# Attention: the q/k transposes move from the probability-transpose PSUM bank to the projection bank, with a new slot schedule and new waits

A Trainium2 kernel in raw Bass, reviewed for correctness before it was run.

## The reference

~~~python
import numpy as np
import jax
import jax.numpy as jnp
def _softmax(x, axis=-1):
    return jax.nn.softmax(x, axis=axis)
def _gelu(x):
    return jax.nn.gelu(x, approximate=True)
def _silu(x):
    return jax.nn.silu(x)
def _sigmoid(x):
    return jax.nn.sigmoid(x)
def _layernorm(x, axis=-1, eps=1e-05):
    m = jnp.mean(x, axis=axis, keepdims=True)
    v = jnp.var(x, axis=axis, keepdims=True)
    return (x - m) / jnp.sqrt(v + eps)
def _scatter_add(tgt, idx, src, axis=0):
    return tgt.at[idx].add(src)
def _segment_sum(src, seg, n):
    return jax.ops.segment_sum(src, seg, n)
kernel_name = 'mk_prb_d1_jaxref_r4_7d77a6'
def setup_inputs(seed: int=0):
    np.random.seed(seed)
    _w = jnp.asarray
    def _L0_attn_setup():
        import jax, jax.numpy as jnp
        import numpy as np
        HEADS = 16
        DIM_HEAD = 64
        ROT_DIM = 32
        SCALE = DIM_HEAD ** (-0.5)
        def _rope(x):
            n = x.shape[2]
            inv_freq = 1.0 / 10000.0 ** (jnp.arange(0, ROT_DIM, 2, dtype=jnp.float32) / ROT_DIM)
            ang = jnp.arange(n, dtype=jnp.float32)[:, None] * inv_freq[None, :]
            cos, sin = (jnp.cos(ang), jnp.sin(ang))
            x_rot, x_pass = (x[..., :ROT_DIM], x[..., ROT_DIM:])
            x1 = x_rot[..., 0::2]
            x2 = x_rot[..., 1::2]
            y1 = x1 * cos - x2 * sin
            y2 = x2 * cos + x1 * sin
            y = jnp.stack([y1, y2], axis=-1).reshape(x_rot.shape)
            return jnp.concatenate([y, x_pass], axis=-1)
        key = jax.random.key(seed)
        ks = jax.random.split(key, 5)
        b, n, d = (4, 512, 256)
        inner = HEADS * DIM_HEAD
        return {'queries': jax.random.normal(ks[0], (b, n, d), jnp.float32), 'Wq': jax.random.normal(ks[1], (d, inner), jnp.float32) * d ** (-0.5), 'Wkv': jax.random.normal(ks[2], (d, 2 * inner), jnp.float32) * d ** (-0.5), 'Wout': jax.random.normal(ks[3], (inner, d), jnp.float32) * inner ** (-0.5), 'bout': jnp.zeros((d,), jnp.float32)}
    _L0_attn_in = _L0_attn_setup()
    def _L0_ffn_setup():
        import jax, jax.numpy as jnp
        import numpy as np
        BLOCK = 16
        _GRID = jnp.array([0.0, 0.5, 1.0, 1.5, 2.0, 3.0, 4.0, 6.0], dtype=jnp.float32)
        _MID = jnp.array([0.25, 0.75, 1.25, 1.75, 2.5, 3.5, 5.0], dtype=jnp.float32)
        def fp4_quant_dequant(x):
            shape = x.shape
            xb = x.reshape(shape[:-1] + (shape[-1] // BLOCK, BLOCK))
            scale = jnp.max(jnp.abs(xb), axis=-1, keepdims=True) / 6.0
            scale = jnp.maximum(scale, jnp.float32(1e-12))
            xn = xb / scale
            idx = jnp.searchsorted(_MID, jnp.abs(xn))
            q = _GRID[idx] * jnp.sign(xn) * scale
            return q.reshape(shape)
        def fp4_linear(x, w):
            xq = fp4_quant_dequant(x)
            wq = fp4_quant_dequant(w)
            return jnp.einsum('bsk,nk->bsn', xq, wq)
        key = jax.random.key(seed)
        k1, k2, k3, k4 = jax.random.split(key, 4)
        H, I = (256, 704)
        x = jax.random.normal(k1, (4, 1024, H), dtype=jnp.float32)
        w_gate = jax.random.normal(k2, (I, H), dtype=jnp.float32) * 0.02
        w_up = jax.random.normal(k3, (I, H), dtype=jnp.float32) * 0.02
        w_down = jax.random.normal(k4, (H, I), dtype=jnp.float32) * 0.02
        return {'x': x, 'w_gate': w_gate, 'w_up': w_up, 'w_down': w_down}
    _L0_ffn_in = _L0_ffn_setup()
    _d = {'L0_attn_queries': _L0_attn_in['queries'], 'L0_attn_Wq': _L0_attn_in['Wq'], 'L0_attn_Wkv': _L0_attn_in['Wkv'], 'L0_attn_Wout': _L0_attn_in['Wout'], 'L0_attn_bout': _L0_attn_in['bout'], 'L0_ffn_w_gate': _L0_ffn_in['w_gate'], 'L0_ffn_w_up': _L0_ffn_in['w_up'], 'L0_ffn_w_down': _L0_ffn_in['w_down']}
    _x0 = _d['L0_attn_queries']
    _d['L0_attn_queries'] = jax.random.normal(jax.random.fold_in(jax.random.key(seed), 1), (4, 1024, 256), dtype=_x0.dtype)
    del _x0
    return _d
def reference(L0_attn_queries, L0_attn_Wq, L0_attn_Wkv, L0_attn_Wout, L0_attn_bout, L0_ffn_w_gate, L0_ffn_w_up, L0_ffn_w_down):
    def _L0_attn_ref(queries, Wq, Wkv, Wout, bout):
        import jax, jax.numpy as jnp
        import numpy as np
        HEADS = 16
        DIM_HEAD = 64
        ROT_DIM = 32
        SCALE = DIM_HEAD ** (-0.5)
        def _rope(x):
            n = x.shape[2]
            inv_freq = 1.0 / 10000.0 ** (jnp.arange(0, ROT_DIM, 2, dtype=jnp.float32) / ROT_DIM)
            ang = jnp.arange(n, dtype=jnp.float32)[:, None] * inv_freq[None, :]
            cos, sin = (jnp.cos(ang), jnp.sin(ang))
            x_rot, x_pass = (x[..., :ROT_DIM], x[..., ROT_DIM:])
            x1 = x_rot[..., 0::2]
            x2 = x_rot[..., 1::2]
            y1 = x1 * cos - x2 * sin
            y2 = x2 * cos + x1 * sin
            y = jnp.stack([y1, y2], axis=-1).reshape(x_rot.shape)
            return jnp.concatenate([y, x_pass], axis=-1)
        b, n, _ = queries.shape
        q = queries @ Wq
        kv = queries @ Wkv
        k, v = jnp.split(kv, 2, axis=-1)
        split_heads = lambda t: t.reshape(b, n, HEADS, DIM_HEAD).transpose(0, 2, 1, 3)
        q, k, v = (split_heads(q), split_heads(k), split_heads(v))
        q, k = (_rope(q), _rope(k))
        sim = jnp.einsum('bhid,bhjd->bhij', q, k) * SCALE
        attn = jax.nn.softmax(sim, axis=-1)
        out = jnp.einsum('bhij,bhjd->bhid', attn, v)
        out = out.transpose(0, 2, 1, 3).reshape(b, n, HEADS * DIM_HEAD)
        return out @ Wout + bout
    def _L0_ffn_ref(x, w_gate, w_up, w_down):
        import jax, jax.numpy as jnp
        import numpy as np
        BLOCK = 16
        _GRID = jnp.array([0.0, 0.5, 1.0, 1.5, 2.0, 3.0, 4.0, 6.0], dtype=jnp.float32)
        _MID = jnp.array([0.25, 0.75, 1.25, 1.75, 2.5, 3.5, 5.0], dtype=jnp.float32)
        def fp4_quant_dequant(x):
            shape = x.shape
            xb = x.reshape(shape[:-1] + (shape[-1] // BLOCK, BLOCK))
            scale = jnp.max(jnp.abs(xb), axis=-1, keepdims=True) / 6.0
            scale = jnp.maximum(scale, jnp.float32(1e-12))
            xn = xb / scale
            idx = jnp.searchsorted(_MID, jnp.abs(xn))
            q = _GRID[idx] * jnp.sign(xn) * scale
            return q.reshape(shape)
        def fp4_linear(x, w):
            xq = fp4_quant_dequant(x)
            wq = fp4_quant_dequant(w)
            return jnp.einsum('bsk,nk->bsn', xq, wq)
        gate = fp4_linear(x, w_gate)
        y = fp4_linear(x, w_up)
        h = jax.nn.silu(gate) * y
        return fp4_linear(h, w_down)
    x = L0_attn_queries
    xn = _layernorm(x, axis=-1)
    x = x + _L0_attn_ref(xn, L0_attn_Wq, L0_attn_Wkv, L0_attn_Wout, L0_attn_bout) + _L0_ffn_ref(xn, L0_ffn_w_gate, L0_ffn_w_up, L0_ffn_w_down)
    return x
_drawn_inputs = setup_inputs
def setup_inputs(seed=0):
    import zlib
    import numpy as np
    out = dict(_drawn_inputs(seed))
    spreads = {'L0_attn_bout': (0.0, 0.1)}
    factors = {}
    for name, (base, spread) in spreads.items():
        noise = np.random.default_rng([zlib.crc32(name.encode()), seed]).standard_normal(out[name].shape)
        drawn = base * np.exp(spread * noise) if base else spread * noise
        out[name] = jnp.asarray(drawn.astype(out[name].dtype))
    for name, factor in factors.items():
        out[name] = (out[name] * factor).astype(out[name].dtype)
    return out
~~~

## The kernel before

This version passed the check below.

Parts that the change does not touch are left out, as marked.

~~~python
from contextlib import ExitStack
import numpy as np
import concourse.bass as bass
from concourse import mybir
F32 = mybir.dt.float32
F32R = mybir.dt.float32r
I32 = mybir.dt.int32
ALU = mybir.AluOpType
ACT = mybir.ActivationFunctionType
AX = mybir.AxisListType
P = 128
BATCH, SEQ, D = 4, 1024, 256
HEADS, DH, ROT = 16, 64, 32
INNER = HEADS * DH
FF = 704
BLOCK16 = 16
TOK = BATCH * SEQ
TILES = TOK // P
DC = D // P
FT = -(-FF // P)
FPAD = FT * P
FH = FF // 2
PAIRS = INNER // P
STEPS = BATCH * PAIRS
QT = SEQ // P
WP = 3 * P
GRP = 4
GCOL = GRP * P
SCALE = DH ** -0.5
EPS = 1e-5
EXPONENT = 0x7F800000
ROUND_AT = 1.5 * 2.0 ** 22
TIE_DOWN = 1.0 + 2.0 ** -21
HI, LO = 0, 1
PARTS = ((HI, HI), (LO, HI), (HI, LO))
class Chain:
    def __init__(self, eng, sem):
        self.eng, self.sem, self.base, self.n = eng, sem, 0, 0
    def turn(self, base):
        self.base, self.n = base, 0
    def mark(self, ins):
# ... lines 42 to 71 left out
QUANT_OPS = 9
def weights_part(nc, sb, psum, sem, io, kept):
# ... lines 74 to 103 left out
    with nc.Block() as block:
# ... lines 105 to 139 left out
        def _(dve):
# ... lines 141 to 147 left out
            for n, (kind, w, c) in enumerate(units):
                dve.wait_ge(high_out, n + 1)
                for src, dst in outputs(n, kind, w, c):
                    last = nc.vector.tensor_tensor(dst[LO], src, dst[HI].bitcast(F32), ALU.subtract)
                last.then_inc(low_out, 1)
            for pr in range(PAIRS):
                u = pr % 2
# ... lines 155 to 182 left out
        def _(act):
            for n, (kind, w, c) in enumerate(units):
                act.wait_ge(turned, n + 1)
                for src, dst in outputs(n, kind, w, c):
                    last = nc.scalar.activation(dst[HI], src, ACT.Copy)
                last.then_inc(high_out, 1)
            for pr in range(PAIRS):
                u = pr % 2
                act.wait_ge(wp_loaded[u], 16 * (pr // 2 + 1))
                if pr >= 2:
                    act.wait_ge(wp_stored[u], 16 * (pr // 2))
                nc.scalar.activation(wp_hl[:, u, HI, :], wp_in[:, u, :], ACT.Copy).then_inc(wp_high, 1)
            act.wait_ge(var_ready, 1)
            nc.scalar.activation(ln[4][:, :], ln[3][:, :], ACT.Sqrt).then_inc(sd_ready, 1)
        @block.tensor
        def _(pe):
            pe.wait_ge(tables_in, 48)
            for n, (kind, w, c) in enumerate(units):
                pe.wait_ge(quantised, w + 1 if kind == "gu" else 3)
                if n >= 2:
                    pe.wait_ge(low_out, n - 1)
                dst = ps[n % 2]
                if kind == "gu":
                    for t in range(FT):
                        last = nc.tensor.transpose(dst[:, t * P:(t + 1) * P],
                                                   wq8[:, w, t * D + c * P:t * D + (c + 1) * P], ident[:, :])
                else:
                    for j in range(c, min(c + 4, FT)):
                        for o in range(DC):
                            at = (j - c) * D + o * P
                            last = nc.tensor.transpose(dst[:, at:at + P],
                                                       wd8[:, o * FPAD + j * P:o * FPAD + (j + 1) * P], ident[:, :])
                last.then_inc(turned, 1)
def ffn_part(nc, sb, psum, sem, io, kept):
    NG = TILES // GRP
# ... lines 218 to 221 left out
    amax = sb("famax", [P, GRP * D // BLOCK16], F32)
    scale = sb("fscale", [P, GRP * D // BLOCK16], F32)
    inv = sb("finv", [P, GRP * D // BLOCK16], F32)
    tmp = (amax, scale, inv, y, m)
    xnT = sb("xnT", [P, GRP, 2, DC, P], F32R)
    xqT = sb("xqT", [P, GRP, 2, DC, P], F32R)
# ... lines 228 to 232 left out
    res = sb("res", [P, 2, D], F32)
    turn = psum("turn", [P, 2 * 512], F32)
    gate_ps = psum("gate_ps", [P, 2, 512], F32)
    up_ps = psum("up_ps", [P, 2, 512], F32)
# ... lines 237 to 247 left out
    PREP, TILE = GRP + QUANT_OPS, QUANT_OPS
    with nc.Block() as block:
        @block.vector
        def _(dve):
            chain = Chain(dve, chain_s)
            def prepare(g):
                if not (type(g) is int and g == 0):
                    dve.wait_ge(x_turned, GRP * g)
                for t in range(GRP):
                    at = g * GRP + t
                    chain.mark(nc.vector.tensor_scalar(
                        xn[:, t * D:(t + 1) * D], x_all[:, bass.ds(at * D, D)], mean[:, bass.ds(at, 1)],
                        rstd[:, bass.ds(at, 1)], ALU.subtract, ALU.mult))
                chain.wait()
                block_scales(nc, chain, xn[:, :], tmp)
                round_blocks(nc, chain, xn[:, :], xq[:, :], tmp).then_inc(group_ready, 1)
            def group(g, last):
                for t in range(GRP):
                    dve.wait_ge(x_high, g * GRP + t + 1)
                    for to, c0 in ((xnT, 0), (xqT, 2 * P)):
                        ins = nc.vector.tensor_tensor(
                            to[:, t, LO, :, :], turn[:, (t % 2) * 512 + c0:(t % 2) * 512 + c0 + 2 * P].rearrange("p (c n) -> p c n", c=DC),
                            to[:, t, HI, :, :].bitcast(F32), ALU.subtract)
                    ins.then_inc(x_low, 1)
                if not last:
                    prepare(g + 1)
                def low_h(t):
                    dve.wait_ge(h_high, g * GRP + t + 1)
                    nc.vector.tensor_tensor(hT[:, LO, :, :], turn[:, 0:FPAD].rearrange("p (c n) -> p c n", c=FT),
                                            hT[:, HI, :, :].bitcast(F32), ALU.subtract).then_inc(h_low, 1)
                def add_rest(t):
                    dve.wait_ge(down_done, g * GRP + t + 1)
                    dve.wait_ge(bias_added, g + 1)
                    if not (type(g) is int and g * GRP + t < 2):
                        dve.wait_ge(res_stored[t % 2], 16 * (g * 2 + t // 2))
                    nc.vector.tensor_tensor(res[:, t % 2, :], down_ps[:, 0:D], xb[:, t * D:(t + 1) * D],
                                            ALU.add).then_inc(res_ready, 1)
                for t in range(GRP):
                    n = g * GRP + t
                    dve.wait_ge(silu_done, n + 1)
                    nc.vector.tensor_tensor(h[:, :].rearrange("p (a n) -> p a n", a=2),
                                            sg[:, :].rearrange("p (a n) -> p a n", a=2),
                                            up_ps[:, :, 0:FH], ALU.mult).then_inc(h_done, 1)
# ... lines 291 to 300 left out
            per = PREP + GRP * TILE
            nc.vector.memset(hq[:, FF:FPAD], 0.0).then_inc(pad_zero, 1)
            prepare(0)
            group(0, False)
            with dve.Fori(1, NG - 1) as g:
                chain.turn(PREP + g * per)
                group(g, False)
                assert chain.n == per
            chain.turn(PREP + (NG - 1) * per)
            group(NG - 1, True)
        @block.gpsimd
# ... lines 312 to 321 left out
        def _(act):
            def group(g, first):
                for t in range(GRP):
                    n = g * GRP + t
                    act.wait_ge(x_turned, n + 1)
                    if t == 0 and not first:
                        act.wait_ge(xn_stored, 16 * g)
                    for to, c0 in ((xnT, 0), (xqT, 2 * P)):
                        ins = nc.scalar.activation(
                            to[:, t, HI, :, :], turn[:, (t % 2) * 512 + c0:(t % 2) * 512 + c0 + 2 * P].rearrange("p (c n) -> p c n", c=DC),
                            ACT.Copy)
                    ins.then_inc(x_high, 1)
                for t in range(GRP):
                    n = g * GRP + t
                    act.wait_ge(gate_up, n + 1)
                    if not (first and t == 0):
                        act.wait_ge(h_done, n)
                    nc.scalar.activation(sg[:, :].rearrange("p (a n) -> p a n", a=2), gate_ps[:, :, 0:FH],
                                         ACT.Silu).then_inc(silu_done, 1)
                    act.wait_ge(h_turned, n + 1)
                    nc.scalar.activation(hT[:, HI, :, :], turn[:, 0:FPAD].rearrange("p (c n) -> p c n", c=FT),
                                         ACT.Copy).then_inc(h_high, 1)
            group(0, True)
            with act.Fori(1, NG) as g:
                group(g, False)
        @block.tensor
        def _(pe):
            pe.wait_ge(pad_zero, 1)
            def group(g, first):
# ... lines 351 to 353 left out
                for t in range(GRP):
# ... lines 355 to 357 left out
                    for i, src in enumerate((xn, xq)):
                        for c in range(DC):
                            ins = nc.tensor.transpose(turn[:, at + (DC * i + c) * P:at + (DC * i + c + 1) * P],
                                                      src[:, t * D + c * P:t * D + (c + 1) * P], ident[:, :])
                    ins.then_inc(x_turned, 1)
                def gate_and_up(t):
                    n = g * GRP + t
                    if t == 0:
                        pe.wait_ge(x_low, g * GRP + GRP)
                    if not (first and t == 0):
                        pe.wait_ge(h_done, n)
                    for w, ps in enumerate((gate_ps, up_ps)):
                        for a in range(2):
                            k = 0
                            for xs, ws in PARTS:
                                for c in range(DC):
                                    ins = nc.tensor.matmul(ps[:, a, 0:FH], xqT[:, t, xs, c, :],
                                                           wgT[:, ws, c, w, a * FH:(a + 1) * FH],
                                                           start=k == 0, stop=k == 3 * DC - 1)
# ... lines 377 to 379 left out
                for t in range(GRP):
# ... lines 381 to 383 left out
                    pe.wait_ge(hq_ready, n + 1)
                    if not (first and t == 0):
                        pe.wait_ge(h_low, n)
                    for j in range(FT):
                        ins = nc.tensor.transpose(turn[:, j * P:(j + 1) * P], hq[:, j * P:(j + 1) * P], ident[:, :])
                    ins.then_inc(h_turned, 1)
                    pe.wait_ge(h_low, n + 1)
                    if not (first and t == 0):
                        pe.wait_ge(res_ready, n)
                    k = 0
                    for hs, ws in PARTS:
                        for j in range(FT):
                            ins = nc.tensor.matmul(down_ps[:, 0:D], hT[:, hs, j, :], wdT[:, ws, j * D:(j + 1) * D],
                                                   start=k == 0, stop=k == 3 * FT - 1)
                            k += 1
# ... lines 399 to 418 left out
def attention_part(nc, sb, psum, sem, io, kept):
    ident, rope = kept["ident"], kept["rope"]
    xT = sb("xT", [P, QT, 2, DC, P], F32R)
    w = [sb(f"w{i}", [P, 2, DC, WP], F32R) for i in range(2)]
    q_hl = [sb(f"q_hl{i}", [P, 2, SEQ], F32R) for i in range(2)]
    k_hi = [sb(f"k_hi{i}", [P, 2, SEQ], F32R) for i in range(2)]
    k_lo = [sb(f"k_lo{i}", [P, 2, SEQ], F32R) for i in range(2)]
    v_hl = [sb(f"v_hl{i}", [P, QT, 2, 2, DH], F32R) for i in range(2)]
    prob = [sb(f"prob{i}", [P, SEQ], F32) for i in range(2)]
    pT = [sb(f"pT{i}", [P, 2, QT, GCOL], F32R) for i in range(2)]
    ab = sb("ab", [P, 2, 4, 2, ROT], F32)
    yrot = sb("yrot", [P, 2, 4, 2, DH], F32)
    neg_max = sb("neg_max", [P, 2], F32)
    sums = sb("sums", [P, 2 * GRP], F32)
    inv_sum = sb("inv_sum", [P, 2 * GRP], F32)
    lowsum = sb("lowsum", [DH, GCOL], F32)
    o_raw = sb("o_raw", [P, 2, GCOL], F32)
    inv_row = sb("inv_row", [P, 2, GCOL], F32)
    o_norm = sb("o_norm", [P, 2, GCOL], F32)
    s_ps = [psum(f"s_ps{i}", [P, 2, 512], F32) for i in range(2)]
    t_ps = [psum(f"t_ps{i}", [P, 512], F32) for i in range(2)]
    o_ps = psum("o_ps", [P, 512], F32)
    a_ps = psum("a_ps", [P, 512], F32)
    x_loaded = [sem(f"x_loaded{t}") for t in range(QT)]
    w_loaded = [sem(f"w_loaded{i}") for i in range(2)]
    scored, max_done, exp_done = sem("scored"), sem("max_done"), sem("exp_done")
    turned, high_out, low_out = sem("p_turned"), sem("p_high_out"), sem("p_low_out")
    pv_done, low_moved, o_added, normed = sem("pv_done"), sem("low_moved"), sem("o_added"), sem("normed")
    inv_done, inv_stored = sem("inv_done"), sem("inv_stored")
    inv_spread = [sem(f"inv_spread{i}") for i in range(2)]
    o_stored = [sem(f"o_stored{i}") for i in range(2)]
    projected, products, rotated, passed = sem("projected"), sem("products"), sem("rotated"), sem("passed")
    v_high, v_low = sem("v_high"), sem("v_low")
    qk_turned, qk_high, qk_low = sem("qk_turned"), sem("qk_high"), sem("qk_low")
    PROJECT = {11 * t // 7: t for t in range(QT)}
    TURN = {slot + 1: t for slot, t in PROJECT.items()}
    SPLIT = {slot + 1: t for slot, t in TURN.items()}
    assert max(SPLIT) < 2 * QT - 2
    def group_of(first, gg, back):
        return not first or gg >= back
    def steps(eng, half_step):
        half_step(0, 0, True, False)
        half_step(1, 1, False, False)
        with eng.Fori(1, STEPS // 2 - 1) as n:
            half_step(n * 2, 0, False, False)
            half_step(n * 2 + 1, 1, False, False)
        half_step(STEPS - 2, 0, False, False)
        half_step(STEPS - 1, 1, False, True)
    def q_view(ap):
        return ap[:, 0:2 * P].rearrange("p (c n) -> p c n", c=2)
    def k_view(ap):
        return ap[:, 2 * P:4 * P].rearrange("p (c n) -> p c n", c=2)
    with nc.Block() as block:
        @block.tensor
        def _(pe):
            def project(s, a, t):
                pe.wait_ge(x_loaded[t], 16 * (s + 1))
                pe.wait_ge(w_loaded[a], 8 * (s - a) + 16)
                if not (type(s) is int and s == 0 and t == 0):
                    pe.wait_ge(v_low, s * QT + t)
                k = 0
                for xs, ws in PARTS:
                    for c in range(DC):
                        ins = nc.tensor.matmul(a_ps[:, 0:WP], xT[:, t, xs, c, :], w[a][:, ws, c, :],
                                               start=k == 0, stop=k == 3 * DC - 1)
                        k += 1
                ins.then_inc(projected, 1)
            def turn(s, a, t):
                pe.wait_ge(rotated, s * QT + t + 1)
                pe.wait_ge(passed, s * QT + t + 1)
                for c in range(4):
                    ins = nc.tensor.transpose(t_ps[0][:, c * P:(c + 1) * P],
                                              yrot[:, t % 2, c, :, :].rearrange("p k d -> p (k d)"), ident[:, :])
                ins.then_inc(qk_turned, 1)
            def scores(a, i, at):
                for half in range(2):
                    for n, k in enumerate((k_hi[a], k_lo[a])):
                        ins = nc.tensor.matmul(s_ps[at % 2][:, half, :], q_hl[a][:, i // QT, (i % QT) * P:(i % QT + 1) * P],
                                               k[:, i // QT, half * 512:(half + 1) * 512], start=n == 0, stop=n == 1)
                ins.then_inc(scored, 1)
            def values(first_step, s, gg, j, va, head, buf):
                if j == 0:
                    pe.wait_ge(low_out, 32 * s + 8 * gg)
                    if group_of(first_step, gg, 2):
                        pe.wait_ge(o_added, 4 * s + gg - 1)
                for kt in (2 * j, 2 * j + 1):
                    for part in (HI, LO):
                        ins = nc.tensor.matmul(o_ps[:, :], v_hl[va][:, kt, head, :, :].rearrange("p h d -> p (h d)"),
                                               pT[buf][:, part, kt, :], start=kt == 0 and part == HI,
                                               stop=kt == QT - 1 and part == LO)
                ins.then_inc(pv_done, 1)
            def half_step(s, a, first, last):
                for i in range(2 * QT):
                    pe.wait_ge(exp_done, 16 * s + i + 1)
                    if i < 2 * QT - 2:
                        scores(a, i + 2, i)
                    elif not last:
                        if i == 2 * QT - 2:
                            pe.wait_ge(qk_low, (s + 2) * QT)
                        scores(1 - a, i + 2 - 2 * QT, i)
                    for half in range(2):
                        if half == 0 and i in SPLIT and not last:
                            pe.wait_ge(qk_low, (s + 1) * QT + SPLIT[i] + 1)
                        if not (first and i == 0):
                            pe.wait_ge(low_out, 32 * s + 2 * i + half - 1)
                        for k in range(4):
                            kt = 4 * half + k
                            ins = nc.tensor.transpose(t_ps[half][:, k * P:(k + 1) * P],
                                                      prob[i % 2][:, kt * P:(kt + 1) * P], ident[:, :])
                        ins.then_inc(turned, 1)
                    if i in PROJECT and not last:
                        project(s + 1, 1 - a, PROJECT[i])
                    gg, j = divmod(i, GRP)
                    if group_of(first, gg, 1):
                        va, head = (a, (gg - 1) // 2) if gg else (1 - a, 1)
                        values(first, s, gg, j, va, head, (gg + 1) % 2)
                    if i in TURN and not last:
                        pe.wait_ge(low_out, 32 * s + 2 * i + 1)
                        turn(s + 1, 1 - a, TURN[i])
            for t in range(QT):
                project(0, 0, t)
                if t:
                    pe.wait_ge(qk_low, t)
                turn(0, 0, t)
            pe.wait_ge(qk_low, QT)
            scores(0, 0, 0)
            scores(0, 1, 1)
            steps(pe, half_step)
            for j in range(GRP):
                values(False, STEPS, 0, j, 1, 1, 1)
        @block.scalar
        def _(act):
            def split_v(s, a, t, first):
                act.wait_ge(projected, s * QT + t + 1)
                plain = a_ps[:, 0:4 * DH].rearrange("p (c k n) -> p c k n", c=4, k=1)[:, :, :, ROT:DH]
                nc.scalar.activation(yrot[:, t % 2, :, :, ROT:DH], plain.to_broadcast([P, 4, 2, DH - ROT]),
                                     ACT.Copy).then_inc(passed, 1)
                if not first:
                    act.wait_ge(pv_done, 16 * (s - 1) + t // 2 - 3)
                nc.scalar.activation(v_hl[a][:, t, :, HI, :], a_ps[:, 2 * P:3 * P].rearrange("p (c n) -> p c n", c=2),
                                     ACT.Copy).then_inc(v_high, 1)
            def split_qk(s, a, t):
                act.wait_ge(qk_turned, s * QT + t + 1)
                nc.scalar.activation(q_hl[a][:, :, t * P:(t + 1) * P], q_view(t_ps[0]), ACT.Copy, scale=SCALE)
                nc.scalar.activation(k_hi[a][:, :, t * P:(t + 1) * P], k_view(t_ps[0]), ACT.Copy).then_inc(qk_high, 1)
            def exponent(n, i):
                act.wait_ge(max_done, n)
                nc.scalar.activation(prob[i % 2][:, :], s_ps[i % 2][:, :, :].rearrange("p a n -> p (a n)"), ACT.Exp,
                                     bias=neg_max[:, i % 2:i % 2 + 1],
                                     accum_out=sums[:, i % 8:i % 8 + 1]).then_inc(exp_done, 1)
            def move_low(groups):
                act.wait_ge(pv_done, groups * GRP)
                nc.scalar.activation(lowsum[:, :], o_ps[DH:P, :], ACT.Copy).then_inc(low_moved, 1)
            def half_step(s, a, first, last):
                for i in range(2 * QT):
                    gg, j = divmod(i, GRP)
                    if i in SPLIT and not last:
                        split_qk(s + 1, 1 - a, SPLIT[i])
                    if j == 0 and group_of(first, gg, 2):
                        move_low(4 * s + gg - 1)
                    if not (last and i == 2 * QT - 1):
                        exponent(16 * s + i + 2, i + 1)
                    for half in range(2):
                        act.wait_ge(turned, 32 * s + 2 * i + half + 1)
                        nc.scalar.activation(pT[gg % 2][:, HI, 4 * half:4 * half + 4, j * P:(j + 1) * P],
                                             t_ps[half][:, :].rearrange("p (k n) -> p k n", k=4),
                                             ACT.Copy).then_inc(high_out, 1)
                    if i in PROJECT and not last:
                        split_v(s + 1, 1 - a, PROJECT[i], first)
            for t in range(QT):
                split_v(0, 0, t, True)
                split_qk(0, 0, t)
            exponent(1, 0)
            steps(act, half_step)
            move_low(4 * STEPS - 1)
            move_low(4 * STEPS)
        @block.vector
        def _(dve):
            def rotate(s, a, t):
                dve.wait_ge(v_high, s * QT + t + 1)
                cs = rope[:, t * 2 * ROT:(t + 1) * 2 * ROT].rearrange("p (k c n) -> p k c n", k=1, c=2)
                src = a_ps[:, 0:4 * DH].rearrange("p (c k n) -> p c k n", c=4, k=1)
                nc.vector.tensor_tensor(ab[:, t % 2, :, :, :], src[:, :, :, 0:ROT].to_broadcast([P, 4, 2, ROT]),
                                        cs.to_broadcast([P, 4, 2, ROT]), ALU.mult).then_inc(products, 1)
                nc.vector.tensor_tensor(v_hl[a][:, t, :, LO, :], a_ps[:, 2 * P:3 * P].rearrange("p (c n) -> p c n", c=2),
                                        v_hl[a][:, t, :, HI, :].bitcast(F32), ALU.subtract).then_inc(v_low, 1)
            def split_qk(s, a, t):
                dve.wait_ge(qk_high, s * QT + t + 1)
                q = q_hl[a][DH:P, :, t * P:(t + 1) * P]
                nc.vector.scalar_tensor_tensor(out=q, in0=q_view(t_ps[0])[DH:P], scalar=SCALE, in1=q.bitcast(F32),
                                               op0=ALU.mult, op1=ALU.subtract)
                nc.vector.tensor_tensor(k_lo[a][:, :, t * P:(t + 1) * P], k_view(t_ps[0]),
                                        k_hi[a][:, :, t * P:(t + 1) * P].bitcast(F32), ALU.subtract).then_inc(qk_low, 1)
            def maximum(n, i):
                dve.wait_ge(scored, n)
                nc.vector.tensor_reduce(neg_max[:, i % 2:i % 2 + 1], s_ps[i % 2][:, :, :], axis=AX.XY, op=ALU.max,
                                        negate=True).then_inc(max_done, 1)
            def add_low(groups, head, buf, free):
                dve.wait_ge(low_moved, groups)
                if free:
                    dve.wait_ge(normed, groups - 2)
                nc.vector.tensor_tensor(o_raw[head * DH:(head + 1) * DH, buf, :], o_ps[0:DH, :], lowsum[:, :],
                                        ALU.add).then_inc(o_added, 1)
            def invert(groups, buf, free):
                dve.wait_ge(exp_done, GRP * groups)
                if free:
                    dve.wait_ge(normed, groups - 2)
                nc.vector.reciprocal(inv_sum[:, buf * GRP:(buf + 1) * GRP],
                                     sums[:, buf * GRP:(buf + 1) * GRP]).then_inc(inv_done, 1)
            def half_step(s, a, first, last):
                for i in range(2 * QT):
                    gg, j = divmod(i, GRP)
                    if i in SPLIT and not last:
                        split_qk(s + 1, 1 - a, SPLIT[i])
                    if j == 0:
                        if group_of(first, gg, 2):
                            add_low(4 * s + gg - 1, (gg // 2 + 1) % 2, gg % 2, group_of(first, gg, 4))
                        if group_of(first, gg, 1):
                            invert(4 * s + gg, (gg + 1) % 2, group_of(first, gg, 3))
                    if not (last and i >= 2 * QT - 2):
                        maximum(16 * s + i + 3, i)
                    for half in range(2):
                        dve.wait_ge(high_out, 32 * s + 2 * i + half + 1)
                        to = pT[gg % 2][:, :, 4 * half:4 * half + 4, j * P:(j + 1) * P]
                        nc.vector.tensor_tensor(to[:, LO], t_ps[half][:, :].rearrange("p (k n) -> p k n", k=4),
                                                to[:, HI].bitcast(F32), ALU.subtract).then_inc(low_out, 1)
                    if i in PROJECT and not last:
                        rotate(s + 1, 1 - a, PROJECT[i])
            for t in range(QT):
                rotate(0, 0, t)
                split_qk(0, 0, t)
            maximum(1, 0)
            maximum(2, 1)
            steps(dve, half_step)
            add_low(4 * STEPS - 1, 1, 0, True)
            invert(4 * STEPS, 1, True)
            add_low(4 * STEPS, 1, 1, True)
        @block.gpsimd
        def _(pool):
            def add_products(s, t):
                pool.wait_ge(products, s * QT + t + 1)
                pairs = ab[:, t % 2, :, :, :].rearrange("p c k (j e) -> p c k j e", e=2)
                out = yrot[:, t % 2, :, :, 0:ROT].rearrange("p c k (j e) -> p c k j e", e=2)
                for e in range(2):
                    cos, sin = pairs[:, :, 0:1, :, e], pairs[:, :, 1:2, :, 1 - e]
                    twice = [P, 4, 2, ROT // 2]
                    ins = nc.gpsimd.tensor_tensor(out[:, :, :, :, e], cos.to_broadcast(twice), sin.to_broadcast(twice), ALU.add)
                ins.then_inc(rotated, 1)
                pool.wait_ge(rotated, s * QT + t + 1)
            def normalise(groups, head, buf, loads, free):
                pool.wait_ge(o_added, groups)
                pool.wait_ge(inv_spread[buf], 16 * loads)
                if free:
                    pool.wait_ge(o_stored[buf], 16 * (loads - 1))
                rows = slice(head * DH, (head + 1) * DH)
                nc.gpsimd.tensor_tensor(o_norm[rows, buf, :], o_raw[rows, buf, :], inv_row[rows, buf, :],
                                        ALU.mult).then_inc(normed, 1)
                pool.wait_ge(normed, groups)
            def half_step(s, a, first, last):
                for i in range(2 * QT):
                    gg, j = divmod(i, GRP)
                    if j == 0 and group_of(first, gg, 2):
                        normalise(4 * s + gg - 1, (gg // 2 + 1) % 2, gg % 2, 2 * s + gg // 2, group_of(first, gg, 4))
                    if i in PROJECT and not last:
                        add_products(s + 1, PROJECT[i])
            for t in range(QT):
                add_products(0, t)
# ... lines 686 to 689 left out
        def _(sp):
# ... lines 691 to 696 left out
            def spread(groups, buf, head):
# ... lines 698 to 701 left out
                sp.wait_ge(inv_stored, 16 * groups)
                sp.dma_start(inv_row[head * DH:(head + 1) * DH, buf, :],
                             io["inv_scratch"][buf].partition_broadcast(DH)).then_inc(inv_spread[buf], 16)
            def store(groups, s, head, buf):
                sp.wait_ge(normed, groups)
                sp.dma_start(io["o_scratch"][bass.ds(s, 1), head * DH:(head + 1) * DH, buf * GCOL:(buf + 1) * GCOL].rearrange("s p n -> p (s n)"),
                             o_norm[head * DH:(head + 1) * DH, buf, :]).then_inc(o_stored[buf], 16)
            def half_step(n, a, first, more):
                s = n * 2 + a
# ... lines 711 to 745 left out
def output_part(nc, sb, psum, sem, io, kept):
# ... lines 747 to 757 left out
    stored = [sem(f"stored{i}") for i in range(2)]
    def turns(eng, step):
        for u in range(2):
            step(0, u, True)
# ... lines 762 to 764 left out
    with nc.Block() as block:
# ... lines 766 to 793 left out
        def _(act):
            act.wait_ge(wo_loaded, 16)
            nc.scalar.activation(wo[:, HI, :], wo_in[:, :], ACT.Copy).then_inc(wo_high, 1)
            def step(b, u, first):
                act.wait_ge(o_loaded[u], 16 * (b + 1))
                if not first:
                    act.wait_ge(mult_done, GRP * (b * 2 + u - 1))
                nc.scalar.activation(o_hl[u][:, HI], o_in[u][:, :, :], ACT.Copy).then_inc(o_high, 1)
            turns(act, step)
        @block.vector
        def _(dve):
            dve.wait_ge(wo_high, 1)
            nc.vector.tensor_tensor(wo[:, LO, :], wo_in[:, :], wo[:, HI, :].bitcast(F32), ALU.subtract).then_inc(wo_low, 1)
            def split(n, u):
                dve.wait_ge(o_high, n + 1)
                nc.vector.tensor_tensor(o_hl[u][:, LO], o_in[u][:, :, :], o_hl[u][:, HI].bitcast(F32),
                                        ALU.subtract).then_inc(o_low, 1)
            def sums(b, u, first):
# ... lines 812 to 814 left out
                for t in range(GRP):
                    dve.wait_ge(mult_done, (b * 2 + u) * GRP + t + 1)
                    nc.vector.tensor_tensor(out[u][:, t, :], ps[t][:, 0:D], rest[u][:, t, :], ALU.add).then_inc(out_ready, 1)
            split(0, 0)
            split(1, 1)
# ... lines 820 to 829 left out
            sums(BATCH - 1, 1, False)
        @block.tensor
        def _(pe):
            pe.wait_ge(wo_low, 1)
            def step(b, u, first):
                pe.wait_ge(o_low, b * 2 + u + 1)
                for t in range(GRP):
                    if not (first and u == 0):
                        pe.wait_ge(out_ready, (b * 2 + u - 1) * GRP + t + 1)
                    k = 0
                    for os, ws in PARTS:
                        for c in range(PAIRS):
                            ins = nc.tensor.matmul(ps[t][:, 0:D], o_hl[u][:, os, c, t * P:(t + 1) * P],
                                                   wo[:, ws, c * D:(c + 1) * D], start=k == 0, stop=k == 3 * PAIRS - 1)
                            k += 1
                    ins.then_inc(mult_done, 1)
            turns(pe, step)
def build(nc, io):
    with ExitStack() as whole:
        def keep(name, shape, dt):
            return whole.enter_context(nc.sbuf_tensor(name, shape, dt))
        def sem(name):
            return whole.enter_context(nc.semaphore(name))
# ... lines 853 to 856 left out
        def part(body):
            with ExitStack() as ctx:
                body(nc,
                     lambda name, shape, dt: ctx.enter_context(nc.sbuf_tensor(name, shape, dt)),
                     lambda name, shape, dt: ctx.enter_context(nc.psum_tensor(name, shape, dt)),
                     sem, io, kept)
        with ExitStack() as early:
            def hold(name, shape, dt):
                kept[name] = early.enter_context(nc.sbuf_tensor(name, shape, dt))
# ... lines 866 to 875 left out
def shape_constants():
# ... lines 877 to 880 left out
    table = table.transpose(1, 0, 2).reshape(P, QT * 2 * ROT)
    return np.concatenate([np.eye(P, dtype=np.float32), table.astype(np.float32)], 1)
def kernel(L0_attn_queries, L0_attn_Wq, L0_attn_Wkv, L0_attn_Wout, L0_attn_bout, L0_ffn_w_gate, L0_ffn_w_up, L0_ffn_w_down):
    import concourse.bacc as bacc
    from concourse.bass_utils import run_bass_kernel_spmd
    def by_pair(w):
        return np.asarray(w).reshape(DC, P, PAIRS, P).transpose(2, 1, 0, 3)
    wkv = np.asarray(L0_attn_Wkv)
    w_pairs = np.concatenate([by_pair(L0_attn_Wq), by_pair(wkv[:, :INNER]), by_pair(wkv[:, INNER:])], -1)
# ... lines 890 to 901 left out
    io = {k[len("in_"):]: nc.dram_tensor(k, a.shape, F32, kind="ExternalInput").ap() for k, a in arrays.items()}
    io["out"] = nc.dram_tensor("out", (TILES, P, D), F32, kind="ExternalOutput").ap()
    io["wp_scratch"] = nc.dram_tensor("wp_scratch", (PAIRS, P, 2, DC * WP), F32).ap()
    io["xn_scratch"] = nc.dram_tensor("xn_scratch", (TILES, P, 2 * DC * P), F32).ap()
    io["part_scratch"] = nc.dram_tensor("part_scratch", (TILES, P, D), F32).ap()
    io["o_scratch"] = nc.dram_tensor("o_scratch", (STEPS, P, SEQ), F32).ap()
    io["inv_scratch"] = nc.dram_tensor("inv_scratch", (2, GCOL), F32).ap()
# ... lines 909 to 912 left out
~~~

## The change

The interleaved projection of the next head pair used to borrow `t_ps[0]` for its q/k transposes, which put it in the way of the probability transposes of the current pair. The change lets those transposes share `a_ps` with the projection matmuls, so `t_ps` serves the softmax pipeline alone. A turn now runs two slots after its projection, and its split follows in the same slot, behind the exponent on ScalarE and the maximum on VectorE. Counts from `so_far` tell each projection and each turn how many earlier users of `a_ps` must have finished.

~~~diff
--- before.py
+++ after.py
@@ -450,11 +450,12 @@
     projected, products, rotated, passed = sem("projected"), sem("products"), sem("rotated"), sem("passed")
     v_high, v_low = sem("v_high"), sem("v_low")
     qk_turned, qk_high, qk_low = sem("qk_turned"), sem("qk_high"), sem("qk_low")
     PROJECT = {11 * t // 7: t for t in range(QT)}
-    TURN = {slot + 1: t for slot, t in PROJECT.items()}
-    SPLIT = {slot + 1: t for slot, t in TURN.items()}
-    assert max(SPLIT) < 2 * QT - 2
+    TURN = {slot + 2: t for slot, t in PROJECT.items()}
+    assert max(TURN) < 2 * QT - 2
+    def so_far(slots, i):
+        return sum(slot <= i for slot in slots)
     def group_of(first, gg, back):
         return not first or gg >= back
     def steps(eng, half_step):
         half_step(0, 0, True, False)
@@ -470,25 +471,27 @@
         return ap[:, 2 * P:4 * P].rearrange("p (c n) -> p c n", c=2)
     with nc.Block() as block:
         @block.tensor
         def _(pe):
-            def project(s, a, t):
+            def project(s, a, t, turns):
                 pe.wait_ge(x_loaded[t], 16 * (s + 1))
                 pe.wait_ge(w_loaded[a], 8 * (s - a) + 16)
                 if not (type(s) is int and s == 0 and t == 0):
                     pe.wait_ge(v_low, s * QT + t)
+                    pe.wait_ge(qk_low, s * QT + turns)
                 k = 0
                 for xs, ws in PARTS:
                     for c in range(DC):
                         ins = nc.tensor.matmul(a_ps[:, 0:WP], xT[:, t, xs, c, :], w[a][:, ws, c, :],
                                                start=k == 0, stop=k == 3 * DC - 1)
                         k += 1
                 ins.then_inc(projected, 1)
-            def turn(s, a, t):
+            def turn(s, a, t, projections):
                 pe.wait_ge(rotated, s * QT + t + 1)
                 pe.wait_ge(passed, s * QT + t + 1)
+                pe.wait_ge(v_low, s * QT + projections)
                 for c in range(4):
-                    ins = nc.tensor.transpose(t_ps[0][:, c * P:(c + 1) * P],
+                    ins = nc.tensor.transpose(a_ps[:, c * P:(c + 1) * P],
                                               yrot[:, t % 2, c, :, :].rearrange("p k d -> p (k d)"), ident[:, :])
                 ins.then_inc(qk_turned, 1)
             def scores(a, i, at):
                 for half in range(2):
@@ -515,32 +518,27 @@
                     elif not last:
                         if i == 2 * QT - 2:
                             pe.wait_ge(qk_low, (s + 2) * QT)
                         scores(1 - a, i + 2 - 2 * QT, i)
+                    if i in TURN and not last:
+                        turn(s + 1, 1 - a, TURN[i], so_far(PROJECT, i - 1))
                     for half in range(2):
-                        if half == 0 and i in SPLIT and not last:
-                            pe.wait_ge(qk_low, (s + 1) * QT + SPLIT[i] + 1)
                         if not (first and i == 0):
-                            pe.wait_ge(low_out, 32 * s + 2 * i + half - 1)
+                            pe.wait_ge(low_out, 32 * s + 2 * (i - 1) + half + 1)
                         for k in range(4):
                             kt = 4 * half + k
                             ins = nc.tensor.transpose(t_ps[half][:, k * P:(k + 1) * P],
                                                       prob[i % 2][:, kt * P:(kt + 1) * P], ident[:, :])
                         ins.then_inc(turned, 1)
-                    if i in PROJECT and not last:
-                        project(s + 1, 1 - a, PROJECT[i])
                     gg, j = divmod(i, GRP)
                     if group_of(first, gg, 1):
                         va, head = (a, (gg - 1) // 2) if gg else (1 - a, 1)
                         values(first, s, gg, j, va, head, (gg + 1) % 2)
-                    if i in TURN and not last:
-                        pe.wait_ge(low_out, 32 * s + 2 * i + 1)
-                        turn(s + 1, 1 - a, TURN[i])
+                    if i in PROJECT and not last:
+                        project(s + 1, 1 - a, PROJECT[i], so_far(TURN, i))
             for t in range(QT):
-                project(0, 0, t)
-                if t:
-                    pe.wait_ge(qk_low, t)
-                turn(0, 0, t)
+                project(0, 0, t, t)
+                turn(0, 0, t, t + 1)
             pe.wait_ge(qk_low, QT)
             scores(0, 0, 0)
             scores(0, 1, 1)
             steps(pe, half_step)
@@ -558,10 +556,10 @@
                 nc.scalar.activation(v_hl[a][:, t, :, HI, :], a_ps[:, 2 * P:3 * P].rearrange("p (c n) -> p c n", c=2),
                                      ACT.Copy).then_inc(v_high, 1)
             def split_qk(s, a, t):
                 act.wait_ge(qk_turned, s * QT + t + 1)
-                nc.scalar.activation(q_hl[a][:, :, t * P:(t + 1) * P], q_view(t_ps[0]), ACT.Copy, scale=SCALE)
-                nc.scalar.activation(k_hi[a][:, :, t * P:(t + 1) * P], k_view(t_ps[0]), ACT.Copy).then_inc(qk_high, 1)
+                nc.scalar.activation(q_hl[a][:, :, t * P:(t + 1) * P], q_view(a_ps), ACT.Copy, scale=SCALE)
+                nc.scalar.activation(k_hi[a][:, :, t * P:(t + 1) * P], k_view(a_ps), ACT.Copy).then_inc(qk_high, 1)
             def exponent(n, i):
                 act.wait_ge(max_done, n)
                 nc.scalar.activation(prob[i % 2][:, :], s_ps[i % 2][:, :, :].rearrange("p a n -> p (a n)"), ACT.Exp,
                                      bias=neg_max[:, i % 2:i % 2 + 1],
@@ -571,14 +569,14 @@
                 nc.scalar.activation(lowsum[:, :], o_ps[DH:P, :], ACT.Copy).then_inc(low_moved, 1)
             def half_step(s, a, first, last):
                 for i in range(2 * QT):
                     gg, j = divmod(i, GRP)
-                    if i in SPLIT and not last:
-                        split_qk(s + 1, 1 - a, SPLIT[i])
                     if j == 0 and group_of(first, gg, 2):
                         move_low(4 * s + gg - 1)
                     if not (last and i == 2 * QT - 1):
                         exponent(16 * s + i + 2, i + 1)
+                    if i in TURN and not last:
+                        split_qk(s + 1, 1 - a, TURN[i])
                     for half in range(2):
                         act.wait_ge(turned, 32 * s + 2 * i + half + 1)
                         nc.scalar.activation(pT[gg % 2][:, HI, 4 * half:4 * half + 4, j * P:(j + 1) * P],
                                              t_ps[half][:, :].rearrange("p (k n) -> p k n", k=4),
@@ -604,11 +602,11 @@
                                         v_hl[a][:, t, :, HI, :].bitcast(F32), ALU.subtract).then_inc(v_low, 1)
             def split_qk(s, a, t):
                 dve.wait_ge(qk_high, s * QT + t + 1)
                 q = q_hl[a][DH:P, :, t * P:(t + 1) * P]
-                nc.vector.scalar_tensor_tensor(out=q, in0=q_view(t_ps[0])[DH:P], scalar=SCALE, in1=q.bitcast(F32),
+                nc.vector.scalar_tensor_tensor(out=q, in0=q_view(a_ps)[DH:P], scalar=SCALE, in1=q.bitcast(F32),
                                                op0=ALU.mult, op1=ALU.subtract)
-                nc.vector.tensor_tensor(k_lo[a][:, :, t * P:(t + 1) * P], k_view(t_ps[0]),
+                nc.vector.tensor_tensor(k_lo[a][:, :, t * P:(t + 1) * P], k_view(a_ps),
                                         k_hi[a][:, :, t * P:(t + 1) * P].bitcast(F32), ALU.subtract).then_inc(qk_low, 1)
             def maximum(n, i):
                 dve.wait_ge(scored, n)
                 nc.vector.tensor_reduce(neg_max[:, i % 2:i % 2 + 1], s_ps[i % 2][:, :, :], axis=AX.XY, op=ALU.max,
@@ -627,17 +625,17 @@
                                      sums[:, buf * GRP:(buf + 1) * GRP]).then_inc(inv_done, 1)
             def half_step(s, a, first, last):
                 for i in range(2 * QT):
                     gg, j = divmod(i, GRP)
-                    if i in SPLIT and not last:
-                        split_qk(s + 1, 1 - a, SPLIT[i])
                     if j == 0:
                         if group_of(first, gg, 2):
                             add_low(4 * s + gg - 1, (gg // 2 + 1) % 2, gg % 2, group_of(first, gg, 4))
                         if group_of(first, gg, 1):
                             invert(4 * s + gg, (gg + 1) % 2, group_of(first, gg, 3))
                     if not (last and i >= 2 * QT - 2):
                         maximum(16 * s + i + 3, i)
+                    if i in TURN and not last:
+                        split_qk(s + 1, 1 - a, TURN[i])
                     for half in range(2):
                         dve.wait_ge(high_out, 32 * s + 2 * i + half + 1)
                         to = pT[gg % 2][:, :, 4 * half:4 * half + 4, j * P:(j + 1) * P]
                         nc.vector.tensor_tensor(to[:, LO], t_ps[half][:, :].rearrange("p (k n) -> p k n", k=4),
~~~

## The check

The check is the build for the chip, then a run in the instruction-level simulator with its race detector on. The run must end, and the outputs must be finite and agree with the reference within bounds. The ways it can end:

A. it passes
B. a data race: two accesses to the same memory (SBUF, PSUM or DRAM) that nothing orders, a PSUM bank conflict among them
C. a semaphore race: a wait that different increments can meet, or an increment or clear that is not ordered with a wait and can change what the wait sees
D. deadlock or hang: instructions wait on each other for ever, whether the build finds the cycle, the simulator stops, or the run times out
E. NaN or inf turns up in an output or on the way
F. wrong values: finite, but they differ from the reference by more than the check allows
G. a read of memory that was never written or still holds another tile's data, or an access out of bounds
H. the build refuses the kernel: no space, an operand or instruction that the hardware rules do not allow, or a check of the builder such as low-precision accumulation
I. the chip stops the program with an error

## The review, before the run

**Schedule.** `PROJECT` has slots 0, 1, 3, 4, 6, 7, 9, 11 for t = 0..7. `TURN` therefore has slots 2, 3, 5, 6, 8, 9, 11, 13. Within a slot PE issues scores, turn, probability transposes, values, project. The order of writers of `a_ps` in one half step is: P0 P1 T0 | T1 P2 P3 T2 | T3 P4 P5 T4 | T5 P6 T6 P7 T7. Each bar marks two turns with no projection between them.

**`a_ps`, the place of least trust.**
- Project after project: `pe.wait_ge(v_low, s * QT + t)` covers both readers, as before.
- Project after turn: `pe.wait_ge(qk_low, s * QT + turns)`. `so_far(TURN, i)` gives 0, 0, 2, 2, 4, 4, 6, 7 at the eight project slots, which is right.
- Turn after project: `pe.wait_ge(v_low, s * QT + projections)`. `so_far(PROJECT, i - 1)` gives 2, 2, 4, 4, 6, 6, 7, 8, which is right.
- Turn after turn: `turn` has no wait on `qk_low`. T2, T4, T6 and T7 inherit one from the project in between. T1, T3 and T5 do not.

Take T1 at i = 3, where the split of T0 is the reader of `a_ps`. ScalarE runs `split_qk` of t = 0 in its slot 2, after `exponent(16 * s + i + 2, i + 1)`. VectorE runs its part in slot 2, before that slot's `low_out` increments. PE's waits between T0 and T1 are:
- Slot 2 probability transposes: `low_out` at 32s+3 and 32s+4. VectorE reaches both in slot 1.
- Slot 2 values: no wait, because j = 2.
- Slot 3 start: `exp_done` at 16s+4. The slot 2 exponent supplies it, and ScalarE issues that exponent before its split.
- T1 itself: `rotated`, `passed` and `v_low` for two projections. All come from projections 0 and 1, finished in slot 1 of the other engines.

None of these follows either split of T0. PE may overwrite all 512 columns of `a_ps` while ScalarE still reads `q_view(a_ps)` and `k_view(a_ps)`, or before VectorE takes the low parts. The first `low_out` wait that would cover the split stands after T1 in slot 3. The wait that would cover it, `qk_low` at two, is in P2 after T1 and so is too late.

The timing is close too. The exponent's increment releases PE, which then has only four score matmuls before T1, while ScalarE has two copies and VectorE two more operations. The Trainium skill's "PSUM — Partial Sum Buffer" page says a TensorE write and a ScalarE or VectorE read of one bank and quadrant are not arbitrated. The same gap recurs at slots 6 and 9 of every half step that prepares a next pair, starting with step 0.

**Checked and found safe.**
- Prologue: `project(0, 0, t, t)` waits for the previous turn's `qk_low`, and `turn(0, 0, t, t + 1)` waits for its own `v_low`.
- `yrot` and `ab` have two slots. P(t) always follows completion of T(t-2) through `qk_low`, so reuse is ordered.
- `t_ps`: `32 * s + 2 * (i - 1) + half + 1` equals the old count, and no other writer remains.
- `v_hl`: the `pv_done` count 16s + t//2 - 3 still matches, and values now come before project.
- Within one split, `qk_high` keeps ScalarE's reads before VectorE's.
- Deadlock: the exponent and the maximum precede the split in their slots and need only earlier slots and the slot's own scores on PE, which stand before the turn, so no cycle was found. `qk_low` reaches (s+2)*QT after slot 13, before the wait in slot 14.
- Semaphores: each changed wait has one incrementing engine and monotone counts.
- Shapes and space: `a_ps` is one full bank of 512 fp32, enough for four 128-column transposes. Dtypes and numerics are unchanged.

Chances: A 4%, B 90%, C 1%, D 2%, E 0.5%, F 1.5%, G 0.5%, H 0.5%, I 0%.
Forecast: B.

## The result

The version failed with a data race.

~~~text
PsumBankConflict: PSUM bank conflict (core 0): PE WRITE(a_ps) and the earlier Activation READ(a_ps) both use PSUM bank 7, partitions 0-31, and nothing orders them: the earlier instruction is Activation instruction #189 and engine PE is only synchronized with Activation instructions through #187. Two engines may not access one 2048-byte PSUM bank within the same 32-partition quadrant at the same time, reads included and whether or not their bytes overlap (here partitions 0-127 on Activation and 0-127 on PE): the bank is one single-ported RAM per partition and the hardware does not arbitrate. On trn2 the NEFF runs to completion and NRT reports TRAINIUM_NC_ERROR_TYPE_PSUM_COLLISION (NRT_EXEC_COMPLETED_WITH_ERR, code 1004), a colliding read can return corrupted data and a colliding Activation or DVE write is mostly dropped; measured for every pairing of a PE write, an Activation read or write and a DVE read or write in one block, clean across quadrants and across banks. Order the two with a semaphore wait, or put them on different banks. (neuron-cc's scheduler fences such pairs, in a pass concourse does not run; Tile serializes the accesses to each PSUM bank.)
Prior Instruction I-4665 : ACT Activation out=[dt.float32r@k_hi1_set:[[2048, 128], [1024, 2], [1, 128]]] in=[dt.float32@a_ps_set+256:[[512, 128], [1, 256]], 0, 1, 0] func=ActivationFunctionType.Copy  update:S[qk_high]++1
Current Instruction I-1848 :  PE Matmult wait:S[v_low]>=10 out=[dt.float32@a_ps_set:[[512, 128], [1, 128]]] in=[dt.float32@ident_set:[[128, 128], [1, 128]], dt.float32@yrot_set+512:[[1024, 128], [1, 128]]] start_tensor_calc=True stop_tensor_calc=True is_transpose=True tile_size=(128, 128) tile_position=(0, 0) 
~~~

## The repair

A later version passed the same check. Against the failing version:

~~~diff
--- before.py
+++ after.py
@@ -483,18 +483,20 @@
                     for c in range(DC):
                         ins = nc.tensor.matmul(a_ps[:, 0:WP], xT[:, t, xs, c, :], w[a][:, ws, c, :],
                                                start=k == 0, stop=k == 3 * DC - 1)
                         k += 1
                 ins.then_inc(projected, 1)
             def turn(s, a, t, projections):
                 pe.wait_ge(rotated, s * QT + t + 1)
                 pe.wait_ge(passed, s * QT + t + 1)
                 pe.wait_ge(v_low, s * QT + projections)
+                if not (type(s) is int and s == 0 and t == 0):
+                    pe.wait_ge(qk_low, s * QT + t)
                 for c in range(4):
                     ins = nc.tensor.transpose(a_ps[:, c * P:(c + 1) * P],
                                               yrot[:, t % 2, c, :, :].rearrange("p k d -> p (k d)"), ident[:, :])
                 ins.then_inc(qk_turned, 1)
             def scores(a, i, at):
                 for half in range(2):
                     for n, k in enumerate((k_hi[a], k_lo[a])):
                         ins = nc.tensor.matmul(s_ps[at % 2][:, half, :], q_hl[a][:, i // QT, (i % QT) * P:(i % QT + 1) * P],
                                                k[:, i // QT, half * 512:(half + 1) * 512], start=n == 0, stop=n == 1)
~~~

## Why

**The two instructions.** The message names them well enough to place both.
- The write is `PE Matmult wait:S[v_low]>=10` from `yrot_set+512`. One t slot of `yrot` holds 4 * 2 * 64 = 512 elements per partition, so t is odd and c is 0.
- In `turn`, the wait is `s * QT + projections` = 10 = 8 + 2. This is step 1 with two projections counted, which `so_far(PROJECT, i - 1)` gives for slots 2 and 3. With t odd it is t = 1 in slot 3 of the first half step.
- The read is an Activation into `k_hi1_set` at column 0, from `a_ps_set+256`, with `S[qk_high]++1`. That is the second copy of `split_qk` for step 1, t = 0.

**Why nothing orders them.** Slots 2 and 3 hold two turns with no projection between them: `TURN` is 2, 3, 5, 6, 8, 9, 11, 13, and `PROJECT` is 0, 1, 3, 4, 6, 7, 9, 11, where a slot's projection stands after its turn. Within a half step the only `qk_low` waits on PE are `pe.wait_ge(qk_low, s * QT + turns)` in `project` and the one at slot 14. The projection of slot 3 comes after the turn of slot 3, and so do the `low_out` waits of slot 3, the first that cover the split of slot 2.

PE's waits between the two turns reach less far:
- `low_out` at 3 and 4 comes from VectorE's slot 1.
- `exp_done` at 4 is set by the exponent of slot 2, which ScalarE issues just before the two copies.
- `rotated`, `passed` and `v_low` come from projections 0 and 1.

The message's "only synchronized with Activation instructions through #187" against a read at #189 fits: exponent, q copy, k copy, if waits carry no number of their own.

**How the change opened it.** The old code ordered the next writer of `t_ps[0]` by `pe.wait_ge(qk_low, (s + 1) * QT + SPLIT[i] + 1)`. The change removed that line and put a `qk_low` wait on `project` only, while `turn` became a second writer of the same bank. Moving `split_qk` behind the exponent on ScalarE also took its copies out of what `exp_done` covers. VectorE's reads would have been uncovered in either order, by reading.

**The repair.** One wait does it: `pe.wait_ge(qk_low, s * QT + t)` at the head of `turn`. For the failing turn it asks for 8 + 1 = 9. The prologue supplies 8, and the split of t = 0 supplies the ninth. VectorE raises `qk_low` on the split's last read of `a_ps`, after it has waited for `qk_high`, so one count covers both engines. This is a cure, not a silencing: the transposes cannot start until the bank's readers have finished. It adds no cycle, because slot 2 of ScalarE and VectorE needs nothing from the later turn, and the repaired version passed.

The condition `if not (type(s) is int and s == 0 and t == 0)` only skips a wait for zero. For t = 2, 4, 6 and 7, and in the prologue, the new wait repeats one that `project` already made. For t = 0 of later steps the projections of slots 0 and 1 have already waited for the same count.

**Not settled.** The message reports one conflict. The same gap for t = 3 in slot 6 and t = 5 in slot 9, the gap against VectorE's reads, and whether any value would have come out wrong are read from the code, not run.

## On a chip

It could do harm: the turn overwrites the very columns that `q_view(a_ps)` and `k_view(a_ps)` read, so q or k could mix tokens of two turns, and the tool message says a PE write that meets a read of the same bank and quadrant ends in error 1004 and can corrupt the read. This rests on the code, on that message and on the Trainium skill's "PSUM — Partial Sum Buffer" page, which describes the same unarbitrated collision. Whether the two would really overlap in time on a chip is not shown.

## The review in hindsight

The review was right, and it named the very pair that the tool reported: the turn of t = 1 in slot 3 against the split of t = 0. The deciding step was to write out all writers of `a_ps` in one half step with bars between adjacent turns, then to check the four kinds of succession separately. "Turn after turn" was the one without a wait. It then listed every PE wait in the window with what supplies it, which closed off the chance that `exp_done` or `low_out` ordered the pair by accident.

There is one small flaw. "Slot 2 values: no wait, because j = 2" does not describe the half step that failed. There `first` is true and `group_of(first, gg, 1)` is false for gg = 0, so no values are issued at all. The conclusion is the same, since neither case adds a wait.

## What to carry to other kernels

When two kinds of work come to share one PSUM bank, list its writers in issue order and check each kind of succession: A after A, A after B, B after A and B after B. A wait placed on one kind of writer covers the other only where the schedule puts one between them. When the order of instructions on a reading engine changes, check again which reads an earlier semaphore increment still covers. Disjoint or identical columns make no difference to the conflict, because the rule is per bank and 32-partition quadrant.
